# A change to a kernel

A Trainium2 kernel in raw Bass. Each change is traced through the code before it is run; then its result is given, and at the end why.

## The inputs

From the reference program:

~~~python
kernel_name = 'mk_xattn_ffn_d2_seqx_r8_12bbb5'
~~~

The reference program's inputs, by name, type and shape:

~~~text
x: float32 [4, 512, 128]
ctx_1024: float32 [4, 32, 128]
L0_xattn_ln_m_g: float32 [128]
L0_xattn_ln_m_b: float32 [128]
L0_xattn_ln_l_g: float32 [128]
L0_xattn_ln_l_b: float32 [128]
L0_xattn_Wq: float32 [128, 1024]
L0_xattn_Wkv: float32 [128, 2048]
L0_xattn_Wout: float32 [1024, 128]
L0_ffn_router_w: float32 [128, 8]
L0_ffn_router_b: float32 [8]
L0_ffn_w1: float32 [8, 128, 1024]
L0_ffn_w2: float32 [8, 512, 128]
L1_xattn_w_q: float32 [128, 128]
L1_xattn_w_kv: float32 [128, 16]
L1_xattn_w_concat: float32 [128, 128]
L1_ffn_Wr: float32 [128, 8]
L1_ffn_Wg: float32 [8, 128, 256]
L1_ffn_Wu: float32 [8, 128, 256]
L1_ffn_Wd: float32 [8, 256, 128]
~~~

## The kernel

This version passes the check below. Parts that the changes do not touch are left out, as marked.

~~~python
from contextlib import ExitStack
import concourse.bass as bass
from concourse import mybir
F32 = mybir.dt.float32
F32R = mybir.dt.float32r
I32 = mybir.dt.int32
U32 = mybir.dt.uint32
ALU = mybir.AluOpType
ACT = mybir.ActivationFunctionType
AX = mybir.AxisListType
P = 128
BANK = 512
EPS = 1e-5
class Steps:
    def __init__(self, sem, names):
        self.sem, self.names = sem, names
    def at(self, run, name):
        return self.sem, run * len(self.names) + self.names.index(name) + 1
def rounds(background, order, steps, lanes):
    for _ in range(steps):
        for job in background[:lanes]:
            try:
                name = next(job)
            except StopIteration:
                background.remove(job)
                continue
            if name is not None:
                order.append(name)
def build(nc, x, ctx, lnm_g, lnm_b, lnl_g, lnl_b, Wq, Wkv, Wout, rw, rb, w1, w2, cq, ckv, cc, Wr, Wg, Wu, Wd, out):
    B, S, D = x.shape
    M = ctx.shape[1]
    INNER = Wq.shape[1]
    DH = 64
    H = INNER // DH
    E = rw.shape[1]
    F_B = w2.shape[1]
    F_D = Wd.shape[1]
    HC = 16
    DC = D // HC
    TPB = S // P
    NT = B * TPB
    KT = S // P
    TOPS_OF = TPB + 1
    PAIRS = H // 2
    N = B * S
    ROW = D + 2
    TILES_B = (N - E) // P + E
    TILES_D = (2 * N - E) // P + E
    KNOWN = [(B - 1, B), (2, 3, B)]
    FIRST = [(0, *(-(-((w + 1) * k * S - E * (P - 1)) // P) - w for k in KNOWN[w][:-1])) for w in range(2)]
    EARLY = [FIRST[0][1], FIRST[1][1]]
    LAG = (1, 2)
    GROUP = 4
    RING = 12
    OTS = GROUP + 2
    ALL = B * PAIRS
    assert D == P and B * M == P and S == BANK and HC * M == BANK
    with ExitStack() as stack:
        def sb(name, *shape, dt=F32):
            return stack.enter_context(nc.sbuf_tensor(name, [P, *shape], dt))
        def sem(name):
            return stack.enter_context(nc.semaphore(name))
        X = sb("X", NT, D)
        NRM = sb("NRM", TPB, ROW)
        WC = sb("WC", 4, D)
        WKREP = WC[:, 3, :]
        CTX, CTXN, CT = (WC[:, i, :] for i in range(3))
        STATS = sb("STATS", B, TPB, 6)
        MV = sb("MV", B, TPB, 2)
        RSTD = sb("RSTD", B, TPB)
        NMR = sb("NMR", B, TPB)
        MINUS_HALF = sb("MINUS_HALF", TPB)
        IDENT = sb("IDENT", P)
        ONES = sb("ONES", P)
        GAINS = sb("GAINS", 4)
        GROWS = WC[0:4, 3, :]
        XT = sb("XT", S)
        CTRAW = sb("CTRAW", P)
        WOUT = sb("WOUT", PAIRS, D)
        KCH = sb("KCH", PAIRS, P, dt=F32R)
        KCF = sb("KCF", PAIRS, P)
        TOPS = sb("TOPS", TPB, 2, 2)
        TOPT = sb("TOPT", P + 16 * TPB)
        MINUS = sb("MINUS", P, dt=F32R)
        with ExitStack() as queries:
            QF = queries.enter_context(nc.sbuf_tensor("QF", [P, GROUP, S], F32))
            TOPROW = queries.enter_context(nc.sbuf_tensor("TOPROW", [P, GROUP, S], F32R))
        BIG = sb("BIG", 3, KT * INNER)
        V = BIG[:, 1:3, :].rearrange("p k (t n) -> p k t n", t=KT)
        VC = sb("VC", B, PAIRS // GROUP, P)
        PT = sb("PT", 4, KT, S)
        PTT = PT[:, :, :, :].rearrange("p a k n -> p (a k n)").rearrange("p (r t h n) -> p r t h n", r=2, t=KT, h=2)
        PTC = sb("PTC", 2, 2, S)
        PSUMS = sb("PSUMS", 2, 2, S)
        ROWS_F = sb("ROWS_F", GROUP + 1, 32)
        REC = sb("REC", S)
        RECS = sb("RECS", S, dt=F32R)
        SPREAD_F = PT[:, 2, 0, :].rearrange("p (a n) -> p a n", a=GROUP)
        MINUS_F = PT[:, 2, 1, 0:P]
        SPREAD = sb("SPREAD", GROUP, P, dt=F32R)
        OT = sb("OT", OTS, S)
        RW = sb("RW", 2, E)
        RB = sb("RB", E)
        RBT = RB[:, :].unsqueeze(1).broadcast_to([P, TPB, E])
        TIE = sb("TIE", TPB, E)
        ROUT = sb("ROUT", 2, 6, TPB, E)
        RSM = sb("RSM", 2, 8, TPB)
        PLACE = sb("PLACE", 2, 3, TPB, E)
        SLOT = sb("SLOT", 2, 2, TPB, dt=I32)
        RUN = sb("RUN", 2, NT + 1, E)
        LOWER = sb("LOWER", P)
        TOKEN = sb("TOKEN", 2 * NT)
        EMPTY = sb("EMPTY", ROW)
        LIST_ROWS = [E * N + TILES_B * P, E * N + TILES_D * P]
        NUMBERS = [sb(f"NUMBERS_{w}", LIST_ROWS[i] // P, dt=I32)[:, :] for i, w in enumerate("bd")]
        LIN = sb("LIN", E * NT)
        INCL = sb("INCL", E, E)
        TAB = sb("TAB", 4, E)
        ROW_OF = sb("ROW_OF", TILES_D, dt=I32)
        DONE = sb("DONE", E)
        NEXT = sb("NEXT", E)
        LINB = sb("LINB", TILES_D)
        W_OF = sb("W_OF", TILES_D, dt=I32)
        KREP = PT[:, 1, 0, 0:P]
        VREP = sb("VREP", B, DC)
        with ExitStack() as first:
            def sb1(name, *shape, dt=F32):
                return first.enter_context(nc.sbuf_tensor(name, [P, *shape], dt))
            WA = sb1("WA", 3, INNER)
            XF = sb1("XF", 2, S)
            QH = sb1("QH", 2, S, dt=F32R)
            KH = sb1("KH", 2, S, dt=F32R)
            KF = sb1("KF", 2, S)
        W2ALL = sb("W2ALL", E * F_B)
        SIL = sb("SIL", 3, BANK)
        XGT = sb("XGT", 3, P)
        XG = sb("XG", RING, ROW)
        PASSED = sb("PASSED", TILES_D, E)
        SHIFT = sb("SHIFT", TILES_D, E)
        HAS = sb("HAS", E, NT)
        TAB8 = sb("TAB8", E, E)
        LINROW = sb("LINROW", 2, TILES_D)
        WS = sb("WS", 4, BANK)
        YS = sb("YS", 8, P)
        CMASK = sb("CMASK", HC)
        CMASK4 = sb("CMASK4", 4)
        CTREP = PT[:, 0, 2, :].rearrange("p (b c k) -> p b c k", b=B, c=4)
        C_BUFS = PTC[:, :, :, :].rearrange("p a b n -> p (a b n)")
        KBD = C_BUFS[:, 0:B * P].rearrange("p (b h k) -> p b h k", b=B, h=4)
        TOPC = C_BUFS[:, BANK:2 * BANK].rearrange("p (t c n) -> p t c n", t=TPB, c=4)
        TOPROWC = C_BUFS[:, 2 * BANK:3 * BANK]
        MINUSC = C_BUFS[:, 3 * BANK:3 * BANK + P]
        VBD = C_BUFS[:, 3 * BANK + P:3 * BANK + P + B * 32].rearrange("p (b n) -> p b n", b=B)
        SUMBD = C_BUFS[:, 3 * BANK + P + B * 32:3 * BANK + P + (B + 1) * 32]
        PSUM = stack.enter_context(nc.psum_tensor("PSUM", [P, 8, BANK], F32))
        W1G, W1U = BIG[:, 0, :], BIG[:, 1, :]
        WGUALL = BIG[:, 0, :]
        WDALL = BIG[:, 1, 0:E * 2 * F_D]
        INTS = [PSUMS[:, 0, i, 0:E * NT].bitcast(I32) for i in range(2)]
        TOKEN_INTS = PSUMS[:, 0, 0, E * NT:E * NT + NT].bitcast(I32)
        NORMS = [BIG[:, 2, i * TPB * ROW:(i + 1) * TPB * ROW] for i in range(2 * B - 1)]
        NORM = [NORMS[b].rearrange("p (t n) -> p t n", t=TPB) for b in range(B)]
        NORM2 = [NORMS[B + b].rearrange("p (t n) -> p t n", t=TPB) for b in range(B - 1)] + [NRM[:, :, :]]
        FEAT = [OT[:, b, :] for b in range(B)]
        QT = [NORMS[b][:, 0:S] for b in range(B)]
        OC = PSUMS[:, :, 0, :]
        def dram(name, rows, width):
            return nc.dram_tensor(name, [rows, width], F32, kind="Internal").ap()
        LIST = [dram("lists_b", E * N + TILES_B * P, ROW), dram("lists_d", E * N + TILES_D * P, ROW)]
        RES = [dram("results_b", N + LIST_ROWS[0], D), dram("results_d", 2 * N + LIST_ROWS[1], D)]
# ... lines 171 to 183 left out
        CONST = Steps(sem("consts"), ["ident0", "ident", "half", "ones", "empty", "numbers", "topt", "minus0", "rows0", "spread0",
# ... lines 185 to 192 left out
        RUN_OF = {name: i for i, name in enumerate(runs)}
        LN = Steps(sem("ln"), ["stats", "aggr"])
        LNP = Steps(sem("ln_pool"), ["eps", "less", "rstd", "bias"])
        s_nrm = sem("normed")
        LNB = [Steps(sem(f"ln_{b}"), ["stats", "aggr"]) for b in range(B)]
        LNBP = [Steps(sem(f"ln_pool_{b}"), ["eps", "less", "rstd", "bias"]) for b in range(B)]
# ... lines 199 to 203 left out
        TURN_OF = {name: i + 1 for i, name in enumerate(turns)}
        s_tr = sem("lane_turned")
        CTD = Steps(sem("ctx_dve"), ["ct", "raw"])
# ... lines 207 to 212 left out
        s_qp, s_kp = sem("queries"), sem("keys")
        s_qh, s_qf, s_kh, s_kf = sem("queries_rounded"), sem("queries_kept"), sem("keys_rounded"), sem("keys_kept")
        s_top, s_max, s_comb = sem("top_scores"), sem("half_max"), sem("row_max")
        s_topt, s_toprow = sem("max_turned"), sem("max_rows")
        s_sc, s_exp = sem("scores"), sem("exps")
# ... lines 218 to 233 left out
        TABLES = Steps(sem("tables"), ["has", "used", "mul", "shift", "incl", "incl2", "passed", "moved", "row", "row_of",
                                       "exp", "w_of"])
        EARLY_TABLES = Steps(sem("early_tables"), ["has", "used", "mul", "shift", "incl", "incl2", "passed", "moved", "row",
                                                   "row_of", "exp", "w_of", "done", "next", "base"])
        MID_TABLES = Steps(sem("mid_tables"), EARLY_TABLES.names)
# ... lines 239 to 243 left out
        CMASKS = Steps(sem("masks"), ["one", "from", "head", "topc", "minus0", "minus1", "minus2", "minus3", "minus4"])
        CD = Steps(sem("kv_dve"), ["wk", "ctrep", "krep", "vrep", "mask4"])
        CP = Steps(sem("kv_pe"), ["k", "v"])
        s_kb, s_vb = sem("kb"), sem("vb")
        s_taken = [sem("taken_b"), sem("taken_d")]
        CPP = [Steps(sem(f"c_pe{b}"), ["turn", "q", "top", "topturn", "scores", "sums", "pv", "made"]) for b in range(B)]
        CPA = [Steps(sem(f"c_act{b}"), ["feat", "q", "toprow", "exp0", "exp1"]) for b in range(B)]
        CPD = [Steps(sem(f"c_dve{b}"), ["top0", "top1", "rec", "normed"]) for b in range(B)]
        s_cadd = sem("c_added")
        TAKES_BANKS = {"values", "context_values", "qk", "top", "max_turn", "scores", "context_scores", "context_sums", "spread", "out", "a_turn", "r0_turn", "r0_logits", "r0_run"}
        ITERATION = (
# ... lines 255 to 257 left out
        def put(i, at, name, a):
            beside[i].setdefault(at, []).append((name, a))
# ... lines 260 to 314 left out
        last = 2 * B - 1
# ... lines 316 to 330 left out
        order_a, place, out_at, sums_at = [], 0, {}, {}
# ... lines 332 to 345 left out
        SCORED = {step: i + 1 for i, step in enumerate(scored)}
        def scores_of(i):
            return SCORED["scores", (i, KT - 1)]
        def context_of(g):
            return SCORED["context_scores", g]
# ... lines 351 to 358 left out
        def rows_done(which, b):
            return s_sent[which][b % 2], 16 * TPB * (which + 1) * (b // 2 + 1)
        def over_e(v):
            return v.unsqueeze(2).broadcast_to([P, TPB, E])
        def stage(which):
            FF, tiles = (F_B, TILES_B) if which == 0 else (F_D, TILES_D)
            return FF, tiles, 0 if which == 0 else TILES_B
        HIDT = WS
        def tables_of(which, j):
            level = FIRST[which].index(j)
            steps = (EARLY_TABLES, MID_TABLES)[level] if level < len(FIRST[which]) - 1 else TABLES
            return steps, which if steps is not MID_TABLES else 0
        def table_made(which, j, name):
            steps, run = tables_of(which, j)
            return steps.at(run, name)
        def tile_banks(which, j):
            if which == 0:
                return (3 if j == 1 else 7, (2, 0)[j % 2], (6, 5)[j % 2]) if j < EARLY[0] else (6 + j % 2, (2, 0)[j % 2], 4 + j % 2)
            return (6, 5)[j] if j < 2 else 7, j % 3, (6, 3)[j % 2], 4 + j % 2
        def fetched(g):
            return s_x[g % 8], 16 * (g // 8 + 1)
        def scattered(g):
            return s_y[g % 8], 16 * (g // 8 + 1)
# ... lines 382 to 420 left out
            def gates_of(first, end):
                sp.dma_start(W1G.rearrange("p (e n) -> p e n", e=E)[:, first:end, :],
                             w1[first:end, :, 0:F_B].rearrange("e p n -> p e n")).then_inc(ld_w1, 16)
# ... lines 424 to 538 left out
            def send(which, b, rows, parts):
                for k, t in parts:
                    pool.indirect_dma_start(
                        LIST[which], bass.IndirectOffsetOnAxis(ap=SLOT[:, b % 2, k, t:t + 1].bitcast(U32), axis=0),
                        rows[k][:, t, :], None).then_inc(s_sent[which][b % 2], 16)
            def scatter(which, j):
                g = stage(which)[2] + j
                pool.wait_ge(s_ysc, g + 1)
                pool.indirect_dma_start(
                    RES[which], bass.IndirectOffsetOnAxis(ap=XG[:, g % RING, D:D + 1].bitcast(U32), axis=0),
                    YS[:, g % 8, :], None).then_inc(s_y[g % 8], 16)
# ... lines 550 to 618 left out
        def scalar_program(act):
            def normalise(run, j, src, dst, n, made=LNP, normed=s_nrm):
                act.wait_ge(*made.at(run, "bias"))
                for t in range(n):
                    last = act.activation(dst(t), src(t), ACT.Identity, scale=RSTD[:, j, t:t + 1], bias=NMR[:, j, t:t + 1])
                last.then_inc(normed, 1)
            def x_of(b):
                return lambda t: X[:, b * TPB + t, :]
            def nrm(t):
                return NRM[:, t, 0:D]
            normalise(RUN_OF["ctx"], 1, lambda t: CTX, lambda t: CTXN, 1)
            def round_context_keys(part):
                act.wait_ge(s_kc, part + 1)
                act.activation(KCH[:, part * GROUP:(part + 1) * GROUP, :].rearrange("p n m -> p (n m)"), PSUM[:, 7 - part, :],
                               ACT.Copy).then_inc(s_kch, 1)
            def keep_weights(j):
                if j in (0, EARLY[0]):
                    act.wait_ge(*(TABLES if j else EARLY_TABLES).at(0, "w_of"))
                if j == 0:
                    act.wait_ge(ld_w1, 80)
                if j >= 2:
                    act.wait_ge(s_gu, j - 1)
                at = act.value_load(W_OF[0:1, j:j + 1], min_val=0, max_val=(E - 1) * BANK)
                act.activation(WS[:, 2 * (j % 2):2 * (j % 2) + 2, :], BIG[:, 0:2, bass.ds(at, BANK)], ACT.Copy).then_inc(s_ws, 1)
            def silu(which, j):
                FF, n_tiles, before = stage(which)
                g = before + j
                act.wait_ge(s_gu, g + 1)
                if which == 0 and j >= 3 or which == 1 and j < 3:
                    act.wait_ge(s_dn, g - 2)
                act.activation(SIL[:, g % 3, 0:FF], PSUM[:, tile_banks(which, j)[1], 0:FF], ACT.Silu).then_inc(s_sil, 1)
            def keep_hidden(j):
                g = TILES_B + j
                act.wait_ge(s_th, j + 1)
                act.activation(HIDT[:, j % 4, 0:F_D], PSUM[:, tile_banks(1, j)[3], 0:F_D], ACT.Copy).then_inc(s_ht, 1)
            def experts(which, first):
                n_tiles = stage(which)[1]
                if which == 0:
                    keep_weights(first)
                    keep_weights(first + 1)
                for j in range(first, n_tiles + which):
                    if j < n_tiles:
                        silu(which, j)
                    if which == 0 and j + 2 < n_tiles:
                        keep_weights(j + 2)
                    if which == 1 and j > first:
                        keep_hidden(j - 1)
            normalise(RUN_OF["a", 0], 0, x_of(0), nrm, TPB)
            round_context_keys(0)
            act.wait_ge(*CONST.at(0, "minus2"))
            act.activation(MINUS[:, :], MINUS_F, ACT.Copy).then_inc(s_const_r, 1)
            for name, a, place, banks in order_a:
                if name == "values":
                    b, kt = a
                    act.wait_ge(s_vp, b * KT + kt + 1)
                    if b >= 2:
                        act.wait_ge(s_pv, (b - 1) * PAIRS)
                    act.activation(V[:, b % 2, kt, :].rearrange("p (a n) -> p a n", a=2), PSUM[:, place:place + 2, :],
                                   ACT.Copy).then_inc(s_v, 1)
                elif name == "context_values":
                    act.wait_ge(s_vctx, 1)
                    act.activation(VC[:, :, :, :].rearrange("p (a b) g n -> p a (b g n)", a=2), PSUM[:, place:place + 2, :],
                                   ACT.Copy).then_inc(s_vc, 1)
                elif name == "context_keys":
                    round_context_keys(a)
                elif name == "spread_rounded":
                    act.wait_ge(*CONST.at(0, "spread"))
                    act.activation(SPREAD[:, :, :], SPREAD_F, ACT.Copy).then_inc(s_const_r, 1)
                elif name == "qk":
                    act.wait_ge(s_qp, a + 1)
                    if a >= 2:
                        act.wait_ge(s_top, TOPS_OF * (a - 1))
                    act.activation(QH[:, a % 2, :], PSUM[:, place, :], ACT.Copy).then_inc(s_qh, 1)
                    if a >= GROUP:
                        act.wait_ge(s_sc, context_of(a // GROUP - 1))
                    act.activation(QF[:, a % GROUP, :], PSUM[:, place, :], ACT.Copy).then_inc(s_qf, 1)
                elif name == "max_turn":
                    act.wait_ge(s_topt, a + 1)
                    if a >= GROUP:
                        act.wait_ge(s_sc, context_of(a // GROUP - 1))
                    act.activation(TOPROW[:, a % GROUP, :], PSUM[:, place, :], ACT.Copy).then_inc(s_toprow, 1)
                elif name == "scores":
                    i, kt = a
                    act.wait_ge(s_sc, SCORED[name, a])
                    if i >= 2 and kt == 0:
                        act.wait_ge(s_pv, i - 1)
                        act.wait_ge(s_ps, 3 * (i - 1))
                    if i == 1 and kt == 0:
                        act.wait_ge(s_const_r, 2)
                    act.activation(PTT[:, i % 2, kt], PSUM[:, place:place + 2, :], ACT.Exp, scale=DH ** -0.5).then_inc(s_exp, 1)
                elif name == "context_scores":
                    act.wait_ge(s_sc, context_of(a))
                    if a >= 2:
                        act.wait_ge(s_bc, 4 * (a - 2) + 2)
                        act.wait_ge(s_rows, GROUP // 2 * (a - 1))
                    act.activation(PTC[:, a % 2], PSUM[:, place:place + 2, :], ACT.Exp, scale=DH ** -0.5).then_inc(s_exp, 1)
                elif name == "pv" and a[1] == KT - 1:
                    i = a[0]
                    act.wait_ge(s_pv, i + 1)
                    if i >= OTS:
                        act.wait_ge(s_out, (i - OTS) // GROUP + 1)
                    act.activation(OT[:, i % OTS, :], PSUM[:, 6, :], ACT.Copy).then_inc(s_ot, 1)
                elif name == "one_over" and a[1] == 0:
                    g = a[0]
                    act.wait_ge(s_rows, GROUP // 2 * (g + 1))
                    if g:
                        act.wait_ge(s_recl, g)
                    act.activation(REC[0:64, :], PSUM[0:64, 7, :], ACT.Copy).then_inc(s_half, 1)
                elif name == "one_over" and a[1] == 3:
                    g = a[0]
# ... lines 729 to 785 left out
        def vector_program(dve):
            def x_of(b):
                return lambda t: X[:, b * TPB + t, :]
            def features(b, bank):
                dve.wait_ge(s_tr, TURN_OF["a", b])
                dve.wait_ge(s_gk, 1)
                if b >= 2:
                    dve.wait_ge(s_kp, (b - 1) * PAIRS)
                    dve.wait_ge(s_vp, (b - 1) * KT)
                dve.tensor_scalar(XF[:, b % 2, :], PSUM[:, bank, :], GAINS[:, 0:1], GAINS[:, 1:2], ALU.mult, ALU.add).then_inc(s_xf, 1)
            def mean_and_variance(run, j, src, n, lane=LN, normed=s_nrm):
                if run:
                    dve.wait_ge(normed, run)
                for t in range(n):
                    last = dve.bn_stats(STATS[:, j, t, :], src(t))
                last.then_inc(lane.sem, 1)
                dve.wait_ge(*lane.at(run, "stats"))
                for t in range(n):
                    last = dve.bn_aggr(MV[:, j, t, :], STATS[:, j, t, :])
                last.then_inc(lane.sem, 1)
# ... lines 806 to 811 left out
            def keep_context_keys(part):
                dve.wait_ge(s_kch, part + 1)
                dve.tensor_copy(KCF[:, part * GROUP:(part + 1) * GROUP, :].rearrange("p n m -> p (n m)"),
                                PSUM[:, 7 - part, :]).then_inc(s_kcf, 1)
# ... lines 816 to 840 left out
                def after(name):
                    dve.wait_ge(*steps.at(run, name))
                def tell(i):
                    i.then_inc(steps.sem, 1)
# ... lines 845 to 910 left out
            def add_to_x(b, bank, made, added, before):
                xb = X[:, b * TPB:(b + 1) * TPB, :]
                dve.wait_ge(*made)
                if before:
                    dve.wait_ge(*before)
                dve.tensor_tensor(xb, xb, PSUM[:, bank, :].rearrange("p (t n) -> p t n", t=TPB), ALU.add).then_inc(added, 1)
# ... lines 917 to 927 left out
                def after(name):
                    dve.wait_ge(*steps.at(run, name))
                def tell(i):
                    i.then_inc(steps.sem, 1)
# ... lines 932 to 992 left out
            TABLE_PARTS = ("used", "shift", "passed", "moved", "rows", "columns")
            LATER_PARTS = [(1, part) for part in (*TABLE_PARTS, "base")] + [(2, part) for part in TABLE_PARTS]
            def keep_x(which, j):
                g = stage(which)[2] + j
                dve.wait_ge(s_tx, g + 1)
                if g >= 3 and (which == 0 or j < 3):
                    dve.wait_ge(s_gu, g - 2)
                dve.tensor_copy(XGT[:, g % 3, :], PSUM[:, tile_banks(which, j)[0], 0:P]).then_inc(s_xt, 1)
            def gated(which, j):
                FF, n_tiles, before = stage(which)
                bank = tile_banks(which, j)[1]
                up = PSUM[:, bank + 1, :] if FF == BANK else PSUM[:, bank, FF:2 * FF]
                sl = SIL[:, (before + j) % 3, 0:FF]
                dve.wait_ge(s_sil, before + j + 1)
                dve.tensor_tensor(sl, sl, up, ALU.mult).then_inc(s_hid, 1)
            def scaled(which, j):
                g = stage(which)[2] + j
                dve.wait_ge(s_dn, g + 1)
                if g >= 8:
                    dve.wait_ge(*scattered(g - 8))
                dve.tensor_scalar(YS[:, g % 8, :], PSUM[:, tile_banks(which, j)[2], 0:D], XG[:, g % RING, D + 1:D + 2], None,
                                  ALU.mult).then_inc(s_ysc, 1)
# ... lines 1015 to 1027 left out
            for name, a, place, banks in order_a:
# ... lines 1029 to 1036 left out
                elif name == "qk":
                    dve.wait_ge(s_kp, a + 1)
                    if a >= 2:
                        dve.wait_ge(s_sc, scores_of(a - 2))
                    dve.tensor_copy(KH[:, a % 2, :], PSUM[:, place + 1, :]).then_inc(s_kh, 1)
                    dve.tensor_copy(KF[:, a % 2, :], PSUM[:, place + 1, :]).then_inc(s_kf, 1)
                elif name == "top":
                    i, c = a
                    dve.wait_ge(s_top, TOPS_OF * i + c + 1)
                    if i and c == 0:
                        dve.wait_ge(s_comb, i)
# ... lines 1048 to 1053 left out
                elif name == "max_turn":
                    dve.wait_ge(s_max, TOPS_OF * (a + 1))
                    if a:
                        dve.wait_ge(s_topt, a)
# ... lines 1058 to 1061 left out
                elif name == "one_over":
                    g, c = a
                    cols = slice(c * P, (c + 1) * P)
                    if c == 0:
                        dve.wait_ge(s_half, g + 1)
                        dve.tensor_tensor(REC[0:64, :], REC[0:64, :], PSUM[64:128, 7, :], ALU.add).then_inc(s_sums, 1)
                        dve.wait_ge(s_sums, g + 1)
                    dve.reciprocal(REC[0:64, cols], REC[0:64, cols]).then_inc(s_rec, 1)
                    if c == 3:
                        if g == 2 * B - 1:
                            tables(0, 0, "rows")
                        dve.wait_ge(s_rech, g + 1)
                        dve.wait_ge(s_rec, 4 * (g + 1))
                        dve.tensor_tensor(RECS[64:128, :], REC[0:64, :], RECS[0:64, :].bitcast(F32), ALU.subtract).then_inc(s_recl, 1)
                elif name == "spread":
                    dve.wait_ge(s_bc, 4 * (a // GROUP) + 3 + a % GROUP // 2)
# ... lines 1078 to 1131 left out
            def take_back(which, k, b):
                xb = X[:, b * TPB:(b + 1) * TPB, :]
                dve.wait_ge(s_back[k][b], 32 if which == 1 and k == 0 else 16)
                if k:
                    dve.wait_ge(s_taken[which], b + 1)
                else:
                    dve.wait_ge(*((s_add, 2 * (b + 1)) if which == 0 else (s_cadd, b + 1)))
                dve.tensor_tensor(xb, xb, PT[:, 2 * k, b, :].rearrange("p (t n) -> p t n", t=TPB), ALU.add).then_inc(s_taken[which], 1)
            for name, a in order_c:
# ... lines 1141 to 1154 left out
                elif name == "c_pv":
# ... lines 1156 to 1161 left out
                    if a >= 2:
                        dve.wait_ge(*CPP[a - 2].at(0, "made"))
                    dve.tensor_tensor(OC[:, a % 2, :], PSUM[:, 4, :], REC[:, :], ALU.mult).then_inc(CPD[a].sem, 1)
                elif name == "c_proj":
                    add_to_x(a, 7, CPP[a].at(0, "made"), s_cadd, (s_taken[0], a + 1))
# ... lines 1167 to 1183 left out
        def tensor_program(pe):
            free = {i: None for i in range(8)}
            def claim(*banks):
                for bank in banks:
                    if free[bank]:
                        pe.wait_ge(*free[bank])
            def release(banks, by):
                for bank in banks:
                    free[bank] = by
            def turned(bank, src, n, done):
                claim(bank)
                for t in range(n):
                    last = pe.transpose(PSUM[:, bank, t * P:(t + 1) * P], src(t), IDENT[:, :])
                last.then_inc(done, 1)
            def keep_busy(bank, n):
                claim(bank)
                for _ in range(n):
                    pe.matmul(PSUM[:, bank, :], MINUS[:, :], SPREAD[:, :, :], start=True, stop=True)
            column = [{}, {}]
            def read_column(which, j):
                column[which][j] = pe.value_load(W_OF[0:1, j:j + 1], min_val=0, max_val=(E - 1) * BANK)
            def turn_x(which, j):
                g = stage(which)[2] + j
                bank = tile_banks(which, j)[0]
                pe.wait_ge(*fetched(g))
                claim(bank)
                if j in FIRST[which]:
                    pe.wait_ge(*table_made(which, j, "w_of"))
                    read_column(which, j)
                pe.transpose(PSUM[:, bank, 0:P], XG[:, g % RING, 0:D], IDENT[:, :]).then_inc(s_tx, 1)
                free[bank] = s_xt, g + 1
            def gate_up(which, j):
# ... lines 1216 to 1222 left out
                if which == 0:
                    pe.wait_ge(s_ws, g + 1)
                    for f in range(2 * FF // P):
                        n, c = divmod(f * P, BANK)
                        last = pe.matmul(PSUM[:, bank + n, c:c + P], WS[:, 2 * (g % 2) + n, c:c + P], XGT[:, g % 3, :],
                                         start=True, stop=True)
# ... lines 1229 to 1237 left out
            def turn_h(j):
                g = TILES_B + j
                bank = tile_banks(1, j)[3]
                pe.wait_ge(s_hid, g + 1)
                if j < 2:
                    claim(bank)
                for f in range(F_D // P):
                    last = pe.transpose(PSUM[:, bank, f * P:(f + 1) * P], SIL[:, g % 3, f * P:(f + 1) * P], IDENT[:, :])
                last.then_inc(s_th, 1)
                free[bank] = s_ht, j + 1
# ... lines 1248 to 1285 left out
            def turn_nrm(run, bank, free_by):
                pe.wait_ge(s_nrm, run + 1)
                turned(bank, lambda t: NRM[:, t, 0:D], TPB, s_tr)
                free[bank] = free_by
            def context_keys(part):
                claim(7 - part)
                for pr in range(part * GROUP, (part + 1) * GROUP):
                    c = slice(pr * P, (pr + 1) * P)
                    last = pe.matmul(PSUM[:, 7 - part, pr % GROUP * P:(pr % GROUP + 1) * P], WA[:, 1, c], CT, start=True, stop=True)
                last.then_inc(s_kc, 1)
                free[7 - part] = s_kcf, part + 1
# ... lines 1297 to 1300 left out
            for name, a, place, banks in order_a:
# ... lines 1302 to 1306 left out
                elif name == "values":
# ... lines 1308 to 1314 left out
                    for n in range(2):
                        last = pe.matmul(PSUM[:, place + n, :], XF[:, k, cols], WA[:, 2, n * BANK:(n + 1) * BANK], start=True, stop=True)
# ... lines 1317 to 1328 left out
                elif name == "qk":
# ... lines 1330 to 1335 left out
                    for w, made in enumerate((s_qp, s_kp)):
                        pe.matmul(PSUM[:, place + w, :], WA[:, w, c], XF[:, k, :], start=True, stop=True).then_inc(made, 1)
                    release(mine[0:1], (s_qf, a + 1))
                    release(mine[1:2], (s_kf, a + 1))
                elif name == "top":
                    i, c = a
                    b, pr = divmod(i, PAIRS)
                    if c == 0:
                        pe.wait_ge(s_qh, i + 1)
                        pe.wait_ge(s_kh, i + 1)
# ... lines 1346 to 1349 left out
                    else:
                        if i % GROUP == 0 and i < PAIRS:
                            pe.wait_ge(s_kch, i // GROUP + 1)
                        for t in range(TPB):
                            for h in range(2):
                                r = slice(DH * h, DH * h + DH)
                                last = pe.matmul(PSUM[:, place + h, t * M:(t + 1) * M], QH[r, i % 2, t * P:(t + 1) * P],
                                                 KCH[r, pr, b * M:(b + 1) * M], start=True, stop=True)
                    last.then_inc(s_top, 1)
                    release(mine, (s_max, TOPS_OF * i + c + 1))
                elif name == "max_turn":
# ... lines 1361 to 1365 left out
                elif name == "scores":
                    i, kt = a
                    k, pr = i % 2, i % PAIRS
                    if kt == 0:
                        pe.wait_ge(s_qf, i + 1)
                        pe.wait_ge(s_kf, i + 1)
                        if i == 0:
                            pe.wait_ge(s_const_r, 1)
                    for step in range(2):
                        if (kt, step) == (0, 1):
                            pe.wait_ge(s_toprow, i + 1)
                        for h in range(2):
                            r = slice(DH * h, DH * h + DH)
                            c = slice(kt * P, (kt + 1) * P)
                            lhs = (KF[r, k, c], MINUS[r, :])[step]
                            rhs = (QF[r, i % GROUP, :], TOPROW[r, i % GROUP, :])[step]
                            last = pe.matmul(PSUM[:, place + h, :], lhs, rhs, start=step == 0, stop=step == 1)
                    last.then_inc(s_sc, 1)
                    release(mine, (s_exp, SCORED[name, a]))
                elif name == "context_scores":
                    b, half = divmod(a, 2)
                    ctx_b = slice(b * M, (b + 1) * M)
                    pe.wait_ge(s_qf, GROUP * (a + 1))
                    if b == 0:
                        pe.wait_ge(s_kcf, half + 1)
                    for step in range(2):
                        if step:
                            pe.wait_ge(s_toprow, GROUP * (a + 1))
                        for p in range(GROUP):
                            for h in range(2):
# ... lines 1396 to 1398 left out
                                last = pe.matmul(PSUM[p * M:(p + 1) * M, place + h, :], lhs, rhs, start=step == 0, stop=step == 1)
                    last.then_inc(s_sc, 1)
                    release(mine, (s_exp, context_of(a)))
                elif name == "pv":
                    i, kt = a
                    b, pr = divmod(i, PAIRS)
                    if kt == 0:
                        pe.wait_ge(s_exp, scores_of(i))
                        pe.wait_ge(s_v, (b + 1) * KT)
                        if i:
# ... lines 1409 to 1432 left out
                elif name == "rows":
# ... lines 1434 to 1447 left out
                    if a == ALL - 1:
                        pe.wait_ge(s_exp, scores_of(a))
                        for kt in range(2, KT):
                            for h in range(2):
# ... lines 1452 to 1466 left out
                elif name == "out":
# ... lines 1468 to 1472 left out
                    for t in range(TPB):
                        for c in range(GROUP):
                            last = pe.matmul(PSUM[:, place, t * P:(t + 1) * P], OT[:, (GROUP * a + c) % OTS, t * P:(t + 1) * P],
                                             WOUT[:, (GROUP * a + c) % PAIRS, :], start=c == 0, stop=c == GROUP - 1)
# ... lines 1477 to 1484 left out
                elif name == "r0_logits":
# ... lines 1486 to 1488 left out
                    for t in range(TPB):
                        last = pe.matmul(PSUM[:, place, t * E:(t + 1) * E], XT[:, t * P:(t + 1) * P], RW[:, 0, :],
                                         start=True, stop=True)
                    last.then_inc(RP0.sem, 1)
                    release(mine, RD0.at(a, "logits"))
                elif name == "r0_run":
# ... lines 1495 to 1498 left out
                    pe.matmul(PSUM[:, place, 0:TPB * E], LOWER[:, :], hot, start=True, stop=True)
                    pe.matmul(PSUM[:, place, TPB * E:2 * TPB * E], ONES[:, :], hot, start=True, stop=True).then_inc(RP0.sem, 1)
                    release(mine, RD0.at(a, "place"))
                elif name == "kv":
                    pe.wait_ge(*CD.at(0, "ctrep"))
                    claim(2)
                    pe.matmul(PSUM[:, 2, 0:P], WKREP, CTRAW[:, :], start=True, stop=True).then_inc(CP.sem, 1)
                    for b in range(B):
                        last = pe.matmul(PSUM[:, 2, P + b * DC:P + (b + 1) * DC], CTREP[:, b, :, :], WC[:, 2, DC:2 * DC],
# ... lines 1508 to 1517 left out
            for name, a in order_c:
# ... lines 1519 to 1522 left out
                elif name == "c_q":
# ... lines 1524 to 1527 left out
                    pe.matmul(PSUM[:, 6, :], WC[:, 0, :], FEAT[a], start=True, stop=True).then_inc(CPP[a].sem, 1)
                    free[6] = CPA[a].at(0, "q")
                elif name == "c_top":
# ... lines 1531 to 1533 left out
                    for t in range(TPB):
                        for c in range(4):
                            r = slice(32 * c, 32 * c + 32)
                            last = pe.matmul(PSUM[:, c, t * P:(t + 1) * P], QT[a][r, t * P:(t + 1) * P], KBD[r, a, :, :],
                                             start=True, stop=True)
                    last.then_inc(CPP[a].sem, 1)
                    free[0] = free[1] = CPD[a].at(0, "top0")
                    free[2] = free[3] = CPD[a].at(0, "top1")
# ... lines 1542 to 1545 left out
                elif name == "c_scores":
# ... lines 1547 to 1549 left out
                    for step in range(2):
                        if step:
                            pe.wait_ge(*CPA[a].at(0, "toprow"))
                        for c in range(4):
                            r = slice(32 * c, 32 * c + 32)
                            last = pe.matmul(PSUM[:, c, :], (KBD[r, a, :, :], MINUSC[r, :])[step], (QT[a][r, :], TOPROWC[r, :])[step],
                                             start=step == 0, stop=step == 1)
                    last.then_inc(CPP[a].sem, 1)
                    free[0] = free[1] = CPA[a].at(0, "exp0")
                    free[2] = free[3] = CPA[a].at(0, "exp1")
                elif name == "c_pv":
                    pe.wait_ge(*CPA[a].at(0, "exp1"))
                    pe.wait_ge(s_vb, a + 2)
                    for bank, columns in ((5, SUMBD), (4, VBD[:, a, :])):
                        claim(bank)
                        for c in range(4):
                            last = pe.matmul(PSUM[32 * c:32 * c + 32, bank, :], columns, PT[:, 2 + a % 2, c, :], start=True, stop=True)
                        last.then_inc(CPP[a].sem, 1)
                    free[4], free[5] = CPD[a].at(0, "normed"), CPD[a].at(0, "rec")
                elif name == "c_proj":
                    pe.wait_ge(*CPD[a].at(0, "normed"))
                    claim(7)
                    for t in range(TPB):
                        last = pe.matmul(PSUM[:, 7, t * P:(t + 1) * P], OC[:, a % 2, t * P:(t + 1) * P], WC[:, 1, :],
                                         start=True, stop=True)
                    last.then_inc(CPP[a].sem, 1)
                    free[7] = s_cadd, a + 1
                elif name == "r_turn":
# ... lines 1578 to 1580 left out
                elif name == "r_logits":
                    pe.wait_ge(*RA1[a].at(0, "xf"))
                    claim(7)
                    for t in range(TPB):
                        last = pe.matmul(PSUM[:, 7, t * E:(t + 1) * E], FEAT[a][:, t * P:(t + 1) * P], RW[:, 1, :],
                                         start=True, stop=True)
                    last.then_inc(RP1[a].sem, 1)
                    free[7] = RD1[a].at(0, "logits")
                elif name == "r_run":
# ... lines 1590 to 1592 left out
                    pe.matmul(PSUM[:, 7, 0:TPB * E], LOWER[:, :], both, start=True, stop=True)
                    pe.matmul(PSUM[:, 7, TPB * E:2 * TPB * E], ONES[:, :], both, start=True, stop=True).then_inc(RP1[a].sem, 1)
                    free[7] = RD1[a].at(0, "place")
            experts(1, 0)
        with nc.Block() as block:
            @block.sync
            def _(eng):
                sync_program(eng)
            @block.gpsimd
            def _(eng):
                pool_program(eng)
            @block.scalar
            def _(eng):
                scalar_program(eng)
            @block.vector
            def _(eng):
                vector_program(eng)
            @block.tensor
            def _(eng):
                tensor_program(eng)
_INS = ['x', 'ctx_1024', 'L0_xattn_ln_m_g', 'L0_xattn_ln_m_b', 'L0_xattn_ln_l_g', 'L0_xattn_ln_l_b', 'L0_xattn_Wq',
        'L0_xattn_Wkv', 'L0_xattn_Wout', 'L0_ffn_router_w', 'L0_ffn_router_b', 'L0_ffn_w1', 'L0_ffn_w2', 'L1_xattn_w_q',
        'L1_xattn_w_kv', 'L1_xattn_w_concat', 'L1_ffn_Wr', 'L1_ffn_Wg', 'L1_ffn_Wu', 'L1_ffn_Wd']
def kernel(**inputs):
# ... lines 1617 to 1622 left out
    for name in _INS:
        a = _np.ascontiguousarray(inputs[name])
        arrays[f"in_{name}"] = a
        args.append(nc.dram_tensor(f"in_{name}", a.shape, _mybir.dt.from_np(a.dtype), kind="ExternalInput").ap())
    shape = _np.shape(inputs["x"])
    args.append(nc.dram_tensor("out_x", shape, _mybir.dt.float32, kind="ExternalOutput").ap())
# ... lines 1629 to 1631 left out
~~~

## The check

Each version is built for the chip and then run in the instruction-level simulator with its race detector on. The run must end, and the outputs must be finite and agree with the reference within bounds. A version can fail by a data race, a semaphore race, a deadlock, NaN or inf, wrong values, a read of memory that it has not written, or a refusal by the build. The simulator fills memory that was never written with NaN and refuses most reads of bytes that still belong to an earlier tile.

## Change 1, to the kernel above

~~~diff
--- before.py
+++ after.py
@@ -129,8 +129,9 @@
             WA = sb1("WA", 3, INNER)
             XF = sb1("XF", 2, S)
             QH = sb1("QH", 2, S, dt=F32R)
+            QL = sb1("QL", 2, S, dt=F32R)
             KH = sb1("KH", 2, S, dt=F32R)
-            KF = sb1("KF", 2, S)
+            KL = sb1("KL", 2, S, dt=F32R)
         W2ALL = sb("W2ALL", E * F_B)
         SIL = sb("SIL", 3, BANK)
         XGT = sb("XGT", 3, P)
@@ -211,7 +212,7 @@
         s_vctx, s_vc = sem("v_ctx"), sem("v_ctx_kept")
         s_vp, s_v = sem("values"), sem("values_kept")
         s_qp, s_kp = sem("queries"), sem("keys")
-        s_qh, s_qf, s_kh, s_kf = sem("queries_rounded"), sem("queries_kept"), sem("keys_rounded"), sem("keys_kept")
+        s_qkh, s_qkl = sem("qk_high"), sem("qk_low")
         s_top, s_max, s_comb = sem("top_scores"), sem("half_max"), sem("row_max")
         s_topt, s_toprow = sem("max_turned"), sem("max_rows")
         s_sc, s_exp = sem("scores"), sem("exps")
@@ -687,11 +688,13 @@
                 elif name == "qk":
                     act.wait_ge(s_qp, a + 1)
                     if a >= 2:
-                        act.wait_ge(s_top, TOPS_OF * (a - 1))
-                    act.activation(QH[:, a % 2, :], PSUM[:, place, :], ACT.Copy).then_inc(s_qh, 1)
+                        act.wait_ge(s_sc, scores_of(a - 2))
+                    act.activation(QH[:, a % 2, :], PSUM[:, place, :], ACT.Copy).then_inc(s_qkh, 1)
+                    act.wait_ge(s_kp, a + 1)
+                    act.activation(KH[:, a % 2, :], PSUM[:, place + 1, :], ACT.Copy).then_inc(s_qkh, 1)
                     if a >= GROUP:
                         act.wait_ge(s_sc, context_of(a // GROUP - 1))
-                    act.activation(QF[:, a % GROUP, :], PSUM[:, place, :], ACT.Copy).then_inc(s_qf, 1)
+                    act.activation(QF[:, a % GROUP, :], PSUM[:, place, :], ACT.Copy).then_inc(s_qkh, 1)
                 elif name == "max_turn":
                     act.wait_ge(s_topt, a + 1)
                     if a >= GROUP:
@@ -1035,11 +1038,11 @@
                     dve.wait_ge(*CONST.at(0, "iota1"))
                     dve.tensor_copy(LIN[:, :], INTS[1][:, :]).then_inc(s_lin, 1)
                 elif name == "qk":
-                    dve.wait_ge(s_kp, a + 1)
-                    if a >= 2:
-                        dve.wait_ge(s_sc, scores_of(a - 2))
-                    dve.tensor_copy(KH[:, a % 2, :], PSUM[:, place + 1, :]).then_inc(s_kh, 1)
-                    dve.tensor_copy(KF[:, a % 2, :], PSUM[:, place + 1, :]).then_inc(s_kf, 1)
+                    dve.wait_ge(s_qkh, 3 * a + 2)
+                    dve.tensor_tensor(KL[:, a % 2, :], PSUM[:, place + 1, :], KH[:, a % 2, :].bitcast(F32),
+                                      ALU.subtract).then_inc(s_qkl, 1)
+                    dve.wait_ge(s_qkh, 3 * a + 3)
+                    dve.tensor_tensor(QL[:, a % 2, :], PSUM[:, place, :], QH[:, a % 2, :].bitcast(F32), ALU.subtract).then_inc(s_qkl, 1)
                 elif name == "top":
                     i, c = a
                     dve.wait_ge(s_top, TOPS_OF * i + c + 1)
@@ -1195,6 +1198,10 @@
                 for t in range(n):
                     last = pe.transpose(PSUM[:, bank, t * P:(t + 1) * P], src(t), IDENT[:, :])
                 last.then_inc(done, 1)
+            def halves(dst, stationary, moving, start=True, stop=True):
+                for n in range(0, P, 64):
+                    last = pe.matmul(dst[n:n + 64], stationary[:, n:n + 64], moving, start=start, stop=stop)
+                return last
             def keep_busy(bank, n):
                 claim(bank)
                 for _ in range(n):
@@ -1224,8 +1231,7 @@
                     pe.wait_ge(s_ws, g + 1)
                     for f in range(2 * FF // P):
                         n, c = divmod(f * P, BANK)
-                        last = pe.matmul(PSUM[:, bank + n, c:c + P], WS[:, 2 * (g % 2) + n, c:c + P], XGT[:, g % 3, :],
-                                         start=True, stop=True)
+                        last = halves(PSUM[:, bank + n, c:c + P], WS[:, 2 * (g % 2) + n, c:c + P], XGT[:, g % 3, :])
                 else:
                     if j == 0:
                         pe.wait_ge(ld_d1, 32)
@@ -1291,7 +1297,7 @@
                 claim(7 - part)
                 for pr in range(part * GROUP, (part + 1) * GROUP):
                     c = slice(pr * P, (pr + 1) * P)
-                    last = pe.matmul(PSUM[:, 7 - part, pr % GROUP * P:(pr % GROUP + 1) * P], WA[:, 1, c], CT, start=True, stop=True)
+                    last = halves(PSUM[:, 7 - part, pr % GROUP * P:(pr % GROUP + 1) * P], WA[:, 1, c], CT)
                 last.then_inc(s_kc, 1)
                 free[7 - part] = s_kcf, part + 1
             pe.wait_ge(*CTD.at(0, "ct"))
@@ -1313,7 +1319,7 @@
                         if b == 0:
                             pe.wait_ge(ld_wv, 16)
                     for n in range(2):
-                        last = pe.matmul(PSUM[:, place + n, :], XF[:, k, cols], WA[:, 2, n * BANK:(n + 1) * BANK], start=True, stop=True)
+                        last = halves(PSUM[:, place + n, :], XF[:, k, cols], WA[:, 2, n * BANK:(n + 1) * BANK])
                     last.then_inc(s_vp, 1)
                     release(mine, (s_v, b * KT + kt + 1))
                 elif name == "context_values":
@@ -1334,15 +1340,13 @@
                     if a == 0:
                         pe.wait_ge(ld_wq, 16)
                     for w, made in enumerate((s_qp, s_kp)):
-                        pe.matmul(PSUM[:, place + w, :], WA[:, w, c], XF[:, k, :], start=True, stop=True).then_inc(made, 1)
-                    release(mine[0:1], (s_qf, a + 1))
-                    release(mine[1:2], (s_kf, a + 1))
+                        halves(PSUM[:, place + w, :], WA[:, w, c], XF[:, k, :]).then_inc(made, 1)
+                    release(mine, (s_qkl, 2 * a + 2))
                 elif name == "top":
                     i, c = a
                     b, pr = divmod(i, PAIRS)
                     if c == 0:
-                        pe.wait_ge(s_qh, i + 1)
-                        pe.wait_ge(s_kh, i + 1)
+                        pe.wait_ge(s_qkh, 3 * i + 2)
                     if c < TPB:
                         for h in range(2):
                             r = slice(DH * h, DH * h + DH)
@@ -1367,25 +1371,24 @@
                     i, kt = a
                     k, pr = i % 2, i % PAIRS
                     if kt == 0:
-                        pe.wait_ge(s_qf, i + 1)
-                        pe.wait_ge(s_kf, i + 1)
+                        pe.wait_ge(s_qkl, 2 * i + 2)
                         if i == 0:
                             pe.wait_ge(s_const_r, 1)
-                    for step in range(2):
-                        if (kt, step) == (0, 1):
+                    for step in range(4):
+                        if (kt, step) == (0, 3):
                             pe.wait_ge(s_toprow, i + 1)
                         for h in range(2):
                             r = slice(DH * h, DH * h + DH)
                             c = slice(kt * P, (kt + 1) * P)
-                            lhs = (KF[r, k, c], MINUS[r, :])[step]
-                            rhs = (QF[r, i % GROUP, :], TOPROW[r, i % GROUP, :])[step]
-                            last = pe.matmul(PSUM[:, place + h, :], lhs, rhs, start=step == 0, stop=step == 1)
+                            lhs = (KH[r, k, c], KL[r, k, c], KH[r, k, c], MINUS[r, :])[step]
+                            rhs = (QH[r, k, :], QH[r, k, :], QL[r, k, :], TOPROW[r, i % GROUP, :])[step]
+                            last = pe.matmul(PSUM[:, place + h, :], lhs, rhs, start=step == 0, stop=step == 3)
                     last.then_inc(s_sc, 1)
                     release(mine, (s_exp, SCORED[name, a]))
                 elif name == "context_scores":
                     b, half = divmod(a, 2)
                     ctx_b = slice(b * M, (b + 1) * M)
-                    pe.wait_ge(s_qf, GROUP * (a + 1))
+                    pe.wait_ge(s_qkh, 3 * GROUP * (a + 1))
                     if b == 0:
                         pe.wait_ge(s_kcf, half + 1)
                     for step in range(2):
@@ -1472,8 +1475,8 @@
                     pe.wait_ge(s_on, 4 * (a + 1))
                     for t in range(TPB):
                         for c in range(GROUP):
-                            last = pe.matmul(PSUM[:, place, t * P:(t + 1) * P], OT[:, (GROUP * a + c) % OTS, t * P:(t + 1) * P],
-                                             WOUT[:, (GROUP * a + c) % PAIRS, :], start=c == 0, stop=c == GROUP - 1)
+                            last = halves(PSUM[:, place, t * P:(t + 1) * P], OT[:, (GROUP * a + c) % OTS, t * P:(t + 1) * P],
+                                          WOUT[:, (GROUP * a + c) % PAIRS, :], start=c == 0, stop=c == GROUP - 1)
                     last.then_inc(s_out, 1)
                     release(mine, (s_add, a + 1))
                 elif name == "a_turn":
@@ -1487,8 +1490,7 @@
                     if a == 0:
                         pe.wait_ge(ld_r, 48)
                     for t in range(TPB):
-                        last = pe.matmul(PSUM[:, place, t * E:(t + 1) * E], XT[:, t * P:(t + 1) * P], RW[:, 0, :],
-                                         start=True, stop=True)
+                        last = halves(PSUM[:, place, t * E:(t + 1) * E], XT[:, t * P:(t + 1) * P], RW[:, 0, :])
                     last.then_inc(RP0.sem, 1)
                     release(mine, RD0.at(a, "logits"))
                 elif name == "r0_run":
@@ -1525,7 +1527,7 @@
                     if a == 0:
                         pe.wait_ge(ld_c, 48)
                     claim(6)
-                    pe.matmul(PSUM[:, 6, :], WC[:, 0, :], FEAT[a], start=True, stop=True).then_inc(CPP[a].sem, 1)
+                    halves(PSUM[:, 6, :], WC[:, 0, :], FEAT[a]).then_inc(CPP[a].sem, 1)
                     free[6] = CPA[a].at(0, "q")
                 elif name == "c_top":
                     pe.wait_ge(*CPA[a].at(0, "q"))
@@ -1534,8 +1536,7 @@
                     for t in range(TPB):
                         for c in range(4):
                             r = slice(32 * c, 32 * c + 32)
-                            last = pe.matmul(PSUM[:, c, t * P:(t + 1) * P], QT[a][r, t * P:(t + 1) * P], KBD[r, a, :, :],
-                                             start=True, stop=True)
+                            last = halves(PSUM[:, c, t * P:(t + 1) * P], QT[a][r, t * P:(t + 1) * P], KBD[r, a, :, :])
                     last.then_inc(CPP[a].sem, 1)
                     free[0] = free[1] = CPD[a].at(0, "top0")
                     free[2] = free[3] = CPD[a].at(0, "top1")
@@ -1552,8 +1553,8 @@
                             pe.wait_ge(*CPA[a].at(0, "toprow"))
                         for c in range(4):
                             r = slice(32 * c, 32 * c + 32)
-                            last = pe.matmul(PSUM[:, c, :], (KBD[r, a, :, :], MINUSC[r, :])[step], (QT[a][r, :], TOPROWC[r, :])[step],
-                                             start=step == 0, stop=step == 1)
+                            last = halves(PSUM[:, c, :], (KBD[r, a, :, :].rearrange("p h k -> p (h k)"), MINUSC[r, :])[step],
+                                          (QT[a][r, :], TOPROWC[r, :])[step], start=step == 0, stop=step == 1)
                     last.then_inc(CPP[a].sem, 1)
                     free[0] = free[1] = CPA[a].at(0, "exp0")
                     free[2] = free[3] = CPA[a].at(0, "exp1")
@@ -1570,8 +1571,7 @@
                     pe.wait_ge(*CPD[a].at(0, "normed"))
                     claim(7)
                     for t in range(TPB):
-                        last = pe.matmul(PSUM[:, 7, t * P:(t + 1) * P], OC[:, a % 2, t * P:(t + 1) * P], WC[:, 1, :],
-                                         start=True, stop=True)
+                        last = halves(PSUM[:, 7, t * P:(t + 1) * P], OC[:, a % 2, t * P:(t + 1) * P], WC[:, 1, :])
                     last.then_inc(CPP[a].sem, 1)
                     free[7] = s_cadd, a + 1
                 elif name == "r_turn":
@@ -1582,8 +1582,7 @@
                     pe.wait_ge(*RA1[a].at(0, "xf"))
                     claim(7)
                     for t in range(TPB):
-                        last = pe.matmul(PSUM[:, 7, t * E:(t + 1) * E], FEAT[a][:, t * P:(t + 1) * P], RW[:, 1, :],
-                                         start=True, stop=True)
+                        last = halves(PSUM[:, 7, t * E:(t + 1) * E], FEAT[a][:, t * P:(t + 1) * P], RW[:, 1, :])
                     last.then_inc(RP1[a].sem, 1)
                     free[7] = RD1[a].at(0, "logits")
                 elif name == "r_run":
~~~

### Trace

1. Hunks in diff order.
 - `KF` leaves scope `first`; `QL` and `KL` (F32R, [P,2,512]) enter it.
 - `s_qh, s_qf, s_kh, s_kf` become `s_qkh, s_qkl`.
 - ACT `qk`: writes `QH`, `KH`, `QF`, three increments of `s_qkh`, and its slot wait moves to `s_sc`.
 - DVE `qk`: `KL` and `QL` as subtractions, two increments of `s_qkl`.
 - PE: new helper `halves`, used in `gate_up`, `context_keys`, `values`, `qk`, `out`, `r0_logits`, `c_q`, `c_top`, `c_scores`, `c_proj`, `r_logits`.
 - PE `qk` releases both banks on `s_qkl`; `top` waits on `s_qkh`; `scores` takes four steps; `context_scores` waits on `s_qkh`.

2. Constants. `HC * M == BANK` gives M=32, and `B * M == P` gives B=4. S=512, KT=TPB=4, NT=16. The value range `(E - 1) * BANK` and `W1G` viewed as E blocks of F_B fit E=8, F_B=512. `BIG` then has KT*INNER=4096 floats a plane, INNER=1024, PAIRS=8, ALL=32.

3. Does the new allocation disturb what shares the bytes of `first`? Offsets from its start, before: `WA` 0–12288, `XF` to 16384, `QH` to 20480, `KH` to 24576, `KF` to 28672. After: `QH` 16384–20480, `QL` to 24576, `KH` to 28672, `KL` to 32768. The later tensors reuse the offsets: `W2ALL` 0–16384, `SIL` to 22528, `XGT` to 24064, `XG` (12*130*4=6240) to 30304, `PASSED` (39*8*4=1248) to 31552, `SHIFT` to 32800, `HAS` to 33312, then `TAB8`, `LINROW`, `WS`, `YS`. The later group is longer than 32768, so the peak does not grow and space closes. `W2ALL` still covers only `WA` and `XF`.

4. `PASSED` and most of `SHIFT` now lie under `KL`, which was not so before; the tail of `XG` (28672–30304) does too. Are they written while `KL` is live? The last `KL` read is `scores (31, 3)`. The printed call `tables(0, 0, "rows")` sits at `one_over` g=7, c=3. By then DVE has waited `s_half` >= 8; ACT raised that after `s_rows` >= 16; on the PE the `rows` step of a=31 follows `pe.wait_ge(s_exp, scores_of(a))`, so those matmuls are complete. "rows" and everything after it is ordered behind the last `KL` read. Gathers into `XG` use row numbers made from those tables, so they follow too. The parts "passed" and "moved", which come before "rows" in `TABLE_PARTS`, are placed in lines left out; if DVE runs them among the last pairs, they would race with `KL`. `HAS` and `TAB8`, the tensors of the earliest table steps by name, start at 32800, just past `KL`. This stays open, with no printed line that shows a fault.

5. New DVE operands: in0 is PSUM fp32, in1 an SBUF bitcast, out SBUF F32R. The Trainium skill's PSUM page allows at most one tensor input from PSUM, and there is one. The `RECS` subtraction already has the same F32R output form with SBUF inputs. Legal.

6. `qk` counts. a=0: ACT increments for `QH` (1), `KH` (2), `QF` (3); DVE waits 2 and writes `KL`, waits 3 and writes `QL`. a=2: 7, 8, 9; DVE waits 8 and 9, `s_qkl` reaches 6. a=31: 94, 95, 96; `s_qkl` 64. One engine increments each semaphore, in FIFO order, so the thresholds identify the copies.

7. Bank collision between ACT and DVE? `KL` reads bank `place + 1` after ACT's `KH` copy of that bank is complete; ACT may then be reading `place` for `QF`, another bank. `QL` reads `place` only at 3a+3, after `QF`. PE writes `place + 1` while ACT reads `place`, again another bank. Release at 2a+2 follows every reader, since DVE waited for `QF`. Closed.

8. Reuse of the two-deep buffers. At a=2, ACT waits `scores_of(0)` before writing `QH` and `KH` slot 0. That PE completion follows its reads of `QH`, `KH`, `KL`, `QL` and also DVE's reads of `KH` and `QH`, because PE waited `s_qkl` >= 2. DVE writes `KL` and `QL` slot 0 after `s_qkh` >= 8, behind that same ACT wait. `top` reads of pair 0 precede its scores, which need `s_toprow`. Matmuls complete in program order per the tensor engine page. Closed.

9. Can ACT hang on `scores_of(a - 2)`? ACT must do the exps of pair a-2 that free banks before it reaches `qk` a. The interleaving (`ITERATION`, `order_a`) is left out. The passing DVE stream already stops in `qk` a for the same event, so `max_turn` of a-2 must lie before it there. For ACT, a `qk` one pair ahead puts the earlier exps behind it; a `qk` two ahead could form a cycle. A residual doubt, not shown by a printed line.

10. `scores`: kt=0 waits 2i+2, so `KL`, `QL`, and by transitivity `KH`, `QH`, are written. Steps 0–2 are KH·QH, KL·QH, KH·QL, and step 3 subtracts the row maximum after `s_toprow` i+1. `start` on step 0 and `stop` on step 3; h=0 and h=1 have separate banks, so one group's start does not clear the other's bits. The dropped KL·QL term is a product of two rounding residues, small. All operands are F32R. Values close.

11. `context_scores` for a=0 waits 12, for a=7 waits 96: the fourth pair's `QF` copy is the third increment, so all four `QF` slots are written. `QF` slot reuse keeps its `context_of` wait.

12. `halves`: n=0 writes partitions 0–63 from stationary columns 0–63, n=64 writes 64–127. Those are disjoint quadrants, so the start flags of one half leave the other's bits alone. In `out`, t=0, c=0 starts both halves, c=1..3 accumulate each, and t=1 starts only once t=0 is finished. The increment rides on the second half, which completes last. Column starts 0 and 64 are legal positions.

13. Shapes passed to `halves`. In `c_top` the 3-D `KBD` is the moving operand and the stationary is 2-D. In `c_scores` `KBD` becomes stationary and is flattened to [32,128], contiguous, before the column slice; an unflattened slice would have cut the h axis. Rows 32c use bank c, so different row tiles do not share a bank. `r0_logits` has 8 moving columns. These close.

14. Weighing. The semaphore arithmetic, bank releases, accumulation flags and shapes close on printed lines. The riskiest new access is `KL` over `PASSED`/`SHIFT`; the `one_over` chain in step 4 orders "rows" after it, while the earlier parts are unseen. Second is ACT's earlier wait for scores. A race on the table buffers is the likeliest failure if one exists; the printed lines favour a pass.

Verdict before the run: it passes the check (chance of passing: 63 in 100).

### Result

The version failed with a data race.

~~~text
RaceCondition: Single-core race (core 0)
WRITE(SHIFT) without proper synchronization with prior op READ(KL) which is PE instruction #2684, but this WRITE is only synchronized with PE instructions through #2681.
Prior Instruction I-9650 :  PE Matmult out=[dt.float32@PSUM_set+1024:[[4096, 128], [1, 512]]] in=[dt.float32r@QH_set+512:[[1024, 64], [1, 512]], dt.float32r@KL_set+640:[[1024, 64], [1, 128]]] start_tensor_calc=False stop_tensor_calc=False tile_size=(64, 128) tile_position=(0, 0) 
Current Instruction I-4721 : DVE TensorTensor wait:S[early_tables]>=7 out=[dt.float32@SHIFT_set:[[312, 1], [1, 40]]] in=[dt.float32@PASSED_set:[[312, 1], [1, 40]], dt.float32@TAB_set+16:[[32, 1], [0, 5], [1, 8]]] op=AluOpType.mult  update:S[early_tables]++1
~~~

## Trying a fix

Step 4 left this open: DVE's SHIFT write, at early_tables>=7, is ordered only through PE #2681, while #2684 reads KL slot 1 beneath it. PASSED overlaps likewise. Both need bytes past 32768; YS, written only after s_dn, can cover KL's tail without enlarging the total.

~~~diff
--- before.py
+++ after.py
@@ -137,4 +137,5 @@
         XGT = sb("XGT", 3, P)
         XG = sb("XG", RING, ROW)
+        YS = sb("YS", 8, P)
         PASSED = sb("PASSED", TILES_D, E)
         SHIFT = sb("SHIFT", TILES_D, E)
@@ -143,5 +144,4 @@
         LINROW = sb("LINROW", 2, TILES_D)
         WS = sb("WS", 4, BANK)
-        YS = sb("YS", 8, P)
         CMASK = sb("CMASK", HC)
         CMASK4 = sb("CMASK4", 4)
~~~

YS takes 30304 to 34400, so PASSED, SHIFT and every later table start past KL's end at 32768, and the space total is unchanged. The first YS write waits for an expert's down matmul, behind the last scores. XG's tail still covers KL, but its gathers depend on the late rows part. The remaining risk is a second fault in the later phases, which the stopped run may not have reached, or in a left-out line. Chance of passing: 84 in 100.

The patched version passed the check.

The run confirms that moving `YS` clears the reported overlap under the same check; the patched version was not run on a chip. It cures the fault, adds no wait and gives up no part of the change. "Both need bytes past 32768" is too strong: a wait on `s_sc` before the early table writes would also give the order, if those writes stand in the DVE stream after all the work that the last scores need from DVE; placed earlier, the wait would deadlock. That gathers into `XG` follow "rows", and that the down matmul before the first `YS` write follows the last scores, rest in part on left-out lines.

## Why change 1 failed

The deciding rule is that two tensors allocated on the same bytes need an order between the last read of those bytes through the first and the first write of them through the second, or bytes of their own. Before the change, scope `first` ended at 28672, below `PASSED` and `SHIFT`, so the early table steps needed no order after the scores.

A chip would be exposed too: the Trainium skill's architecture page calls unsynchronised concurrent access to one memory a real hazard. Low key parts could be overwritten before they are read.

The trace in hindsight. Step 4 had the right bytes and the right suspicion: "if DVE runs them among the last pairs, they would race with `KL`". Step 14 then leaned on the "rows" chain for a forecast of a pass. That chain protects "rows" and what follows; it says nothing of "passed" and "moved", which come earlier in `TABLE_PARTS`.

The printed code pointed the other way. `KNOWN = [(B - 1, B), (2, 3, B)]` has the first tables made from three of four batches: `FIRST[0]` is (0, 5), so the early tables cover 5 tiles of 8 experts, and nothing in that count needs the last batch. The printed call holds "rows" back to `g == 2 * B - 1`, and no printed line holds back the earlier parts.

With the overlap already established, the trace needed either a wait that orders "passed" and "moved" after the `KL` reads, or a forecast that weighed its absence more heavily. The offsets in steps 3 and 4 recount correctly.

To carry over. When a change lengthens a scope whose bytes later tensors reuse, list each tensor newly covered and find what orders its first write, step by step, after the last read of the old buffer, or give it bytes of its own. A wait that guards a later step of the same sequence does not cover the earlier ones.
